# A change to a kernel

A Trainium2 kernel in raw Bass. Each change is traced through the code before it is run; then its result is given, and at the end why.

## The inputs

From the reference program:

~~~python
kernel_name = 'mk_gnn_preln_d1_gnn_r8_4a04e2'
_drawn_inputs = setup_inputs
def setup_inputs(seed: int=0):
    np.random.seed(seed)
    _w = jnp.asarray
    def _rec_inputs():
        import jax
        import jax.numpy as jnp
        _gk = jax.random.key(seed)
        x = -0.0003713 + 1 * jax.random.normal(jax.random.fold_in(_gk, 1), (12500, 128), jnp.float32)
        src = jax.random.randint(jax.random.fold_in(_gk, 2), (200000,), 0, 12500, jnp.int32)
        dst = jnp.minimum((12500 * jax.random.uniform(jax.random.fold_in(_gk, 3), (200000,)) ** 2.0).astype(jnp.int32), 99999)
        _o = jnp.argsort(dst, stable=True)
        src = src[_o]
        dst = dst[_o]
        edge_type_4 = jax.random.randint(jax.random.fold_in(_gk, 12), (200000,), 0, 4, jnp.int32)
        return (x, src, dst, edge_type_4)
    x, src, dst, edge_type_4 = _rec_inputs()
    def _L0_gnn_setup():
        import jax, jax.numpy as jnp
        import numpy as np
        N_NODES = 12500
        N_EDGES = 75000
        IN_FEATS = 128
        OUT_FEATS = 128
        N_ETYPES = 4
        key = jax.random.key(seed)
        k_x, k_ei, k_et, k_w, k_b = jax.random.split(key, 5)
        x = jax.random.normal(k_x, (N_NODES, IN_FEATS), dtype=jnp.float32)
        edge_index = jax.random.randint(k_ei, (2, N_EDGES), 0, N_NODES, dtype=jnp.int64)
        edge_types = jax.random.randint(k_et, (N_EDGES,), 0, N_ETYPES, dtype=jnp.int64)
        W = jax.random.normal(k_w, (N_ETYPES, IN_FEATS, OUT_FEATS), dtype=jnp.float32) * (1.0 / np.sqrt(IN_FEATS))
        b = jax.random.normal(k_b, (N_ETYPES, OUT_FEATS), dtype=jnp.float32) * 0.01
        return {'x': x, 'edge_index': edge_index, 'edge_types': edge_types, 'W': W, 'b': b}
    _L0_gnn_all = _L0_gnn_setup()
    _L0_gnn_in = {k: v for k, v in _L0_gnn_all.items() if k in ('W', 'b')}
    del _L0_gnn_all
    return {'x': x, 'src': src, 'dst': dst, 'edge_type_4': edge_type_4, 'L0_gnn_W': _L0_gnn_in['W'], 'L0_gnn_b': _L0_gnn_in['b']}
def setup_inputs(seed=0):
    import zlib
    import numpy as np
    out = dict(_drawn_inputs(seed))
    spreads = {}
    factors = {'L0_gnn_b': 2.754}
    for name, (base, spread) in spreads.items():
        noise = np.random.default_rng([zlib.crc32(name.encode()), seed]).standard_normal(out[name].shape)
        drawn = base * np.exp(spread * noise) if base else spread * noise
        out[name] = jnp.asarray(drawn.astype(out[name].dtype))
    for name, factor in factors.items():
        out[name] = (out[name] * factor).astype(out[name].dtype)
    return out
~~~

## The kernel

This version passes the check below. Parts that the changes do not touch are left out, as marked.

~~~python
import concourse.bass as bass
import numpy as np
from concourse import mybir
F32 = mybir.dt.float32
I32 = mybir.dt.int32
ALU = mybir.AluOpType
ACT = mybir.ActivationFunctionType
AX = mybir.AxisListType
P = 128
EPS = 1e-5
SB_TILES = 8
SLOTS = 5
BANKS = 4
LAG = 3
EARLY_SBS = 15
EARLY_ROUNDS = 2
GROUP = 14
STATS_STEPS = 7
STORE_TILES = (14, 28, 42, 56, 70, 84, 94)
Y_SLOTS = 7
def gnn_program(nc, x, src, dst, etype, w, b, out, table):
    n_nodes, d = x.shape
    n_edges = src.shape[0]
    n_types = w.shape[0]
    ydim = n_types * d
    node_tiles = -(-n_nodes // P)
    full_node_tiles = n_nodes // P
    node_tail = n_nodes - full_node_tiles * P
# ... lines 29 to 31 left out
    groups = node_tiles // GROUP
    full_chunks = full_edge_tiles // P
    tail_rows = full_edge_tiles - full_chunks * P
    chunks = 2 * groups
    sb_per_chunk = P // SB_TILES
    full_sbs = edge_tiles // SB_TILES
    last_tiles = edge_tiles - full_sbs * SB_TILES
    rounds = (full_sbs - EARLY_SBS) // SLOTS
    early_tiles = EARLY_SBS * SB_TILES
    pad_dst = node_tiles * P - 1
    type_step = 1 << pad_dst.bit_length()
    assert d == P and n_types * P == 512 and node_tiles % GROUP == 0 and GROUP % Y_SLOTS == 0 and GROUP % 2 == 0
    assert BANKS == LAG + 1 and SLOTS > LAG
    assert rounds * SLOTS + EARLY_SBS == full_sbs and last_tiles and edge_tail and node_tail
    assert full_node_tiles % GROUP == GROUP - 1 and full_chunks < chunks and early_tiles <= P and pad_dst >= n_nodes and n_types * type_step < 1 << 24
    def sb(name, shape, dt=F32):
        return nc.alloc_sbuf_tensor(name, shape, dt)
    def ps(name, shape):
        return nc.alloc_psum_tensor(name, shape, F32)
    def sem(name):
        return nc.alloc_semaphore(name)
    acc = sb("acc", [P, node_tiles, d])
    table_row = sb("table_row", [P, chunks, P], I32)
    dst_col = sb("dst_col", [P, chunks, P])
    ident = sb("ident", [P, P])
    node_iota = sb("node_iota", [P, P])
    tile_base = sb("tile_base", [P, node_tiles])
    key_iota = sb("key_iota", [P, n_types, P])
    w_sb = sb("w_sb", [d, n_types, d])
    eps = sb("eps", [P, 1])
    lists = sb("lists", [P, 3 * chunks, P], I32)
# ... lines 63 to 67 left out
    lohi_sb = sb("lohi_sb", [chunks, 2, sb_per_chunk], I32)
    ranges_by_chunk = sb("ranges_by_chunk", [chunks, sb_per_chunk, 4], I32)
    ranges = sb("ranges", [1, chunks, sb_per_chunk * 4], I32)
    order = sb("order", [1, full_sbs + 1])
    store_after = sb("store_after", [1, len(STORE_TILES)], I32)
    bias = sb("bias", [P, ydim])
    stats = sb("stats", [P, GROUP, 6])
# ... lines 75 to 86 left out
    early_x = sb("early_x", [P, early_tiles, d])
# ... lines 88 to 96 left out
    early_onehot = stage[:, key_end:key_end + SB_TILES * P].rearrange("p (t n) -> p t n", n=P)
# ... lines 98 to 100 left out
    h_sums = bias[:, :].rearrange("f (t n) -> f t n", n=P)
    edge_counts = sb("edge_counts", [P, P])
    b_rows = sb("b_rows", [P, d])
    own_messages = sb("messages", [P, SLOTS - 1, SB_TILES, d])
    own_onehot = sb("onehot", [P, SB_TILES, P])
    assert d == P and SLOTS * SB_TILES <= 3 * chunks
    shared = [lists[:, k * SB_TILES:(k + 1) * SB_TILES, :].bitcast(F32) for k in range(SLOTS)]
    messages = [own_messages[:, k, :, :] for k in range(SLOTS - 1)] + [shared[SLOTS - 1]]
    onehots = [own_onehot[:, :, :]] + shared[0:SLOTS - 1]
    ps_y = ps("ps_y", [P, 2, 512])
    ps_sum = ps("ps_sum", [P, BANKS, 512])
    ps_t = ps_sum[:, BANKS - 2:BANKS, :]
    ps_i = ps("ps_i", [P, 4, P])
    ps_node = ps("ps_node", [P, P])
    ps_key = ps_i[:, :, :].rearrange("p t n -> p (t n)")
    loaded_src0 = sem("loaded_src0")
    loaded_first = sem("loaded_first")
    loaded_edges = sem("loaded_edges")
# ... lines 119 to 123 left out
    consts = sem("consts")
    own_steps = sem("own_steps")
# ... lines 126 to 135 left out
    lohi_transposed = sem("lohi_transposed")
    ranges_made = sem("ranges_made")
    ranges_ready = sem("ranges_ready")
    stats_taken = sem("stats_taken")
    mean_var_ready = sem("mean_var_ready")
    std_ready = sem("std_ready")
    rstd_ready = sem("rstd_ready")
    norm_ready = sem("norm_ready")
    h_ready = sem("h_ready")
# ... lines 145 to 159 left out
    e_used = sem("e_used")
# ... lines 161 to 163 left out
    onehot_ready = [sem(f"onehot_ready{half}") for half in range(2)]
    first_half_done = sem("first_half_done")
    pair_done = sem("pair_done")
    pair_added = sem("pair_added")
    store_after_ready = sem("store_after_ready")
    sbs_passed = sem("sbs_passed")
    stored = sem("stored")
    flat_ranges = ranges[:, :, :].rearrange("p c s -> p (c s)")
    flat_rows = table_row[:, :, :].rearrange("p c t -> p (c t)")
    flat_dst = dst_col[:, :, :].rearrange("p c t -> p (c t)")
    flat_acc = acc[:, :, :].rearrange("p n f -> p (n f)")
# ... lines 175 to 180 left out
    max_pairs = full_sbs * node_tiles + node_tiles
    def halves(tiles):
        return (0, -(-tiles // 2)), (-(-tiles // 2), tiles)
    def wait(eng, signal, value):
        if not isinstance(value, int) or value > 0:
            eng.wait_ge(signal, value)
    def load_range(eng, s):
        regs = [eng.alloc_register(f"{eng.engine.name}_{n}_{nc.next_id()}") for n in ("lo", "hi")]
        eng.reg_load(regs, flat_ranges[0:1, bass.ds(s * 4, 2)])
        return (eng.snap(regs[0], min_val=0, max_val=node_tiles - 1),
                eng.snap(regs[1], min_val=1, max_val=node_tiles), regs)
    def counter(eng, name, start=0):
        reg = eng.alloc_register(f"{eng.engine.name}_{name}")
        eng.reg_mov(reg, start)
        return reg, lambda: eng.snap(reg, min_val=start, max_val=max_pairs + start)
    def groups_of(eng, group):
        group(0, False)
        with eng.Fori(1, groups - 1) as g:
            group(g, False)
        group(groups - 1, True)
    with nc.Block() as block:
        @block.sync
        def _(sp):
# ... lines 204 to 220 left out
            def sp_group(g, tiles):
                if tiles:
                    wait(sp, loaded_x_rest, g * 16)
                    at = (g + 2) * GROUP
                    sp.dma_start(flat_acc[:, bass.ds(at * d, tiles * d)].rearrange("p (n f) -> p n f", f=d),
                                 x[bass.ds(at * P, tiles * P), :].rearrange("(n p) f -> p n f", p=P)).then_inc(loaded_x_rest, 16)
                for i in range(GROUP):
                    n = g * GROUP + i
                    sp.wait_ge(y_ready, n + 3)
                    sp.dma_start(table[bass.ds(n * P, P), :], y[:, i % Y_SLOTS, :]).then_inc(y_stored[i % Y_SLOTS], 16)
# ... lines 231 to 234 left out
            with sp.Fori(groups - 2, groups) as g:
                sp_group(g, 0)
            sp.wait_ge(ranges_made, 1)
            sp.dma_start(ranges[:, :, :], ranges_by_chunk[:, :, :].rearrange("c s k -> c (s k)")).then_inc(ranges_ready, 16)
            sp.wait_ge(store_after_ready, 1)
            at = 0
            for n, end in enumerate(STORE_TILES):
                last_touched = sp.value_load(store_after[0:1, n:n + 1], min_val=0, max_val=full_sbs + 1)
                sp.wait_ge(sbs_passed, last_touched + LAG)
                sp.dma_start(out[at * P:end * P, :].rearrange("(n p) f -> p n f", p=P), acc[:, at:end, :]).then_inc(stored, 16)
                at = end
            sp.wait_ge(sbs_passed, full_sbs + 1 + LAG)
            sp.dma_start(out[at * P:full_node_tiles * P, :].rearrange("(n p) f -> p n f", p=P),
                         acc[:, at:full_node_tiles, :]).then_inc(stored, 16)
            sp.dma_start(out[full_node_tiles * P:n_nodes, :], acc[0:node_tail, full_node_tiles, :]).then_inc(stored, 16)
            sp.wait_ge(stored, (len(STORE_TILES) + 2) * 16)
        @block.gpsimd
        def _(pool):
# ... lines 253 to 258 left out
            pool.iota(tile_base[:, :], pattern=[[P, node_tiles]], base=0, channel_multiplier=0,
                      allow_small_or_imprecise_dtypes=True).then_inc(consts, 1)
            pool.iota(key_iota[:, :, :], pattern=[[type_step, n_types], [1, P]], base=0, channel_multiplier=0,
                      allow_small_or_imprecise_dtypes=True).then_inc(consts, 1)
            run = EARLY_ROUNDS * SLOTS
            mixed = EARLY_SBS * (run + 1)
            for part, pattern, base in ((order[:, 0:EARLY_SBS], [[run + 1, EARLY_SBS]], run + 1),
                                        (order[:, EARLY_SBS:mixed].rearrange("p (i m) -> p i m", m=run),
                                         [[run + 1, EARLY_SBS], [1, run]], 1),
                                        (order[:, mixed:full_sbs + 1], [[1, full_sbs + 1 - mixed]], mixed + 1)):
                pool.iota(part, pattern=pattern, base=base, channel_multiplier=0,
                          allow_small_or_imprecise_dtypes=True).then_inc(consts, 1)
            pool.wait_ge(early_cols, 1)
            for t in range(early_tiles):
                pool.indirect_dma_start(early_x[:, t, :], None, x,
                                        bass.IndirectOffsetOnAxis(ap=src_col[:, t:t + 1], axis=0)).then_inc(early_gathered, 16)
            for k in range(Y_SLOTS):
                pool.wait_ge(y_stored[k], 16 * node_tiles // Y_SLOTS)
# ... lines 277 to 290 left out
        def _(act):
# ... lines 292 to 335 left out
            with act.Fori(0, EARLY_SBS) as i:
# ... lines 337 to 340 left out
                for t in range(SB_TILES):
                    nc.scalar.activation(e_h[:, t, :], flat_early[:, bass.ds((i * SB_TILES + t) * d, d)], ACT.Relu,
                                         bias=e_shift[:, t:t + 1], scale=e_rstd[:, t:t + 1]).then_inc(e_h_ready, 1)
                lo, hi, regs = load_range(act, i)
                with act.Fori(lo, hi):
                    p = pair()
                    act.wait_ge(key_onehot_free, p * (SB_TILES // 2) + (SB_TILES // 2 + 2))
                    nc.scalar.copy(h_sums[:, :, :], ps_y[:, 0, :].rearrange("f (t n) -> f t n", n=P))
                    nc.scalar.copy(edge_counts[:, :], ps_y[:, 1, 0:P]).then_inc(h_sums_ready, 1)
# ... lines 350 to 353 left out
        def _(dve):
# ... lines 355 to 424 left out
                    if i in index_steps:
                        index_to_f32(g, index_steps.index(i))
            groups_of(dve, dve_group)
            dve.wait_ge(lohi_transposed, 2)
            for m, op in enumerate((ALU.min, ALU.max)):
                nc.vector.tensor_reduce(lohi_sb[:, m, :], ps_t[0:chunks, m, 0:P].rearrange("c (s t) -> c s t", t=SB_TILES),
                                        AX.X, op).then_inc(own_steps, 1)
            nc.vector.memset(ranges_by_chunk[:, :, :], 0).then_inc(own_steps, 1)
            dve.wait_ge(own_steps, 3)
            nc.vector.tensor_scalar(lohi_sb[:, :, :], lohi_sb[:, :, :], P.bit_length() - 1, None,
                                    ALU.arith_shift_right).then_inc(own_steps, 1)
            dve.wait_ge(own_steps, 4)
            nc.vector.tensor_copy(ranges_by_chunk[:, :, 0], lohi_sb[:, 0, :]).then_inc(own_steps, 1)
            dve.wait_ge(own_steps, 5)
            nc.vector.tensor_scalar_add(ranges_by_chunk[:, :, 1], lohi_sb[:, 1, :], 1.0).then_inc(ranges_made, 1)
            nc.vector.memset(type_mask[:, :, :], 0.0).then_inc(own_steps, 1)
            nc.vector.memset(ps_sum[:, :, 0:d], 0.0).then_inc(pair_added, 1)
            dve.wait_ge(early_transposed, 2)
            nc.vector.tensor_copy(type_col[:, :], ps_i[:, 0, 0:early_tiles]).then_inc(own_steps, 1)
            dve.wait_ge(own_steps, 7)
            dve.wait_ge(index_cols, groups + 1)
            dve.wait_ge(consts, 8)
            nc.vector.scalar_tensor_tensor(out=key_col[:, :], in0=type_col[:, :], scalar=float(type_step),
                                           in1=dst_col[:, 0, 0:early_tiles], op0=ALU.mult, op1=ALU.add).then_inc(own_steps, 1)
            nc.vector.tensor_copy(ps_node[:, :], node_iota[:, :]).then_inc(iotas_in_psum, 1)
            nc.vector.tensor_copy(ps_key, key_iota[:, :, :].rearrange("p t n -> p (t n)")).then_inc(iotas_in_psum, 1)
            dve.wait_ge(own_steps, 8)
            dve.wait_ge(ranges_ready, 16)
            for k in range(Y_SLOTS):
                dve.wait_ge(y_stored[k], 16 * node_tiles // Y_SLOTS)
            los = flat_ranges.rearrange("p (s k) -> p s k", k=4)[:, 0:full_sbs + 1, 0]
            for n, end in enumerate(STORE_TILES):
                nc.vector.scalar_tensor_tensor(out=last_touch[:, n, :], in0=los, scalar=float(end), in1=order[:, :],
                                               op0=ALU.is_lt, op1=ALU.mult).then_inc(own_steps, 1)
            dve.wait_ge(own_steps, 8 + len(STORE_TILES))
            nc.vector.tensor_reduce(store_after[:, :], last_touch[:, :, :], AX.X, ALU.max).then_inc(store_after_ready, 1)
            dve.wait_ge(early_gathered, 16 * early_tiles)
            dve.sem_inc(key_onehot_free, 2)
            dve.wait_ge(iotas_in_psum, 2)
            pair_reg, pair = counter(dve, "pair", 1)
            p_reg, early_count = counter(dve, "early_pair")
            needed_reg = dve.alloc_register("dve_pairs_needed")
            tile_regs = [counter(dve, f"tile_{n}_before")[0] for n in range(1, LAG + 1)]
            def add_sums(q, tile_reg, ahead=0):
                tile = dve.snap(tile_reg, min_val=0, max_val=node_tiles - 1)
                dve.wait_ge(pair_added, q + ahead)
                dve.wait_ge(pair_done, q + ahead)
                at = flat_acc[:, bass.ds(tile * d, d)]
                return nc.vector.tensor_tensor(at, at, ps_sum[:, bass.ds((q + (1 + ahead)) % BANKS, 1), 0:d], ALU.add)
            def superblock(s, home, tiles, early=False):
                lo, hi, regs = load_range(dve, s)
                dve.reg_mov(needed_reg, 1)
                with dve.Fori(lo, hi) as j:
                    q = pair()
                    needed = dve.snap(needed_reg, min_val=1, max_val=max_pairs + LAG)
                    for half, (a, z) in enumerate(halves(tiles)):
                        dve.wait_ge(pair_done if half else first_half_done, needed)
                        nc.vector.scalar_tensor_tensor(
                            out=home[:, a:z, :],
                            in0=ps_node[:, :].unsqueeze(1).broadcast_to([P, z - a, P]),
                            scalar=tile_base[:, bass.ds(j, 1)],
                            in1=flat_dst[:, bass.ds(s * SB_TILES + a, z - a)].unsqueeze(2).broadcast_to([P, z - a, P]),
                            op0=ALU.add, op1=ALU.is_equal).then_inc(onehot_ready[half], 1)
                    if early:
                        p = early_count()
                        for u in range(tiles // 2):
                            dve.wait_ge(key_onehot_free, p * (tiles // 2) + (u + 1))
                            nc.vector.scalar_tensor_tensor(
                                out=key_onehot[:, u % 2, :, :],
                                in0=ps_key.unsqueeze(1).broadcast_to([P, 2, ydim]),
                                scalar=tile_base[:, bass.ds(j, 1)],
                                in1=key_col[:, bass.ds(s * SB_TILES + 2 * u, 2)].unsqueeze(2).broadcast_to([P, 2, ydim]),
                                op0=ALU.add, op1=ALU.is_equal).then_inc(key_onehot_ready, 1)
                        dve.reg_add(p_reg, p_reg, 1)
                    add_sums(q, tile_regs[LAG - 1]).then_inc(pair_added, 1)
                    for n in range(LAG - 1, 0, -1):
                        dve.reg_mov(tile_regs[n], tile_regs[n - 1])
                    dve.reg_mov(tile_regs[0], j)
                    dve.reg_add(needed_reg, pair_reg, LAG)
                    dve.reg_add(pair_reg, pair_reg, 1)
                dve.wait_ge(pair_added, pair())
                dve.sem_inc(sbs_passed, 1)
                for r in regs:
                    dve.free_register(r)
            def early_rows(i):
                for t in range(SB_TILES):
                    nc.vector.bn_stats(e_stats[:, t, :], flat_early[:, bass.ds((i * SB_TILES + t) * d, d)]).then_inc(e_stats_taken, 1)
                dve.wait_ge(e_stats_taken, (i + 1) * SB_TILES)
                dve.wait_ge(e_used, i + 1)
                nc.vector.tensor_tensor(
                    type_mask[:, :, 0:n_types], node_iota[:, 0:n_types].unsqueeze(1).broadcast_to([P, SB_TILES, n_types]),
                    type_col[:, bass.ds(i * SB_TILES, SB_TILES)].unsqueeze(2).broadcast_to([P, SB_TILES, n_types]),
                    ALU.is_equal).then_inc(e_mask_ready, 1)
                for t in range(SB_TILES):
                    nc.vector.bn_aggr(e_mean_var[:, t, :], e_stats[:, t, :]).then_inc(e_mean_var_ready, 1)
            def early_norm(i):
                dve.wait_ge(e_std_ready, i + 1)
                nc.vector.reciprocal(e_rstd[:, :], e_std[:, :]).then_inc(e_rstd_ready, 1)
                dve.wait_ge(e_rstd_ready, i + 1)
                nc.vector.scalar_tensor_tensor(out=e_shift[:, :], in0=e_mean_var[:, :, 0], scalar=-1.0,
                                               in1=e_rstd[:, :], op0=ALU.mult, op1=ALU.mult).then_inc(e_norm_ready, 1)
            with dve.Fori(0, EARLY_SBS) as i:
                s = EARLY_SBS + i * (EARLY_ROUNDS * SLOTS)
                for m in range(EARLY_ROUNDS * SLOTS):
                    superblock(s + m, onehots[m % SLOTS], SB_TILES)
                    if m == LAG:
                        early_rows(i)
                    elif m == 2 * LAG:
                        early_norm(i)
                superblock(i, early_onehot, SB_TILES, early=True)
            with dve.Fori(EARLY_SBS * EARLY_ROUNDS, rounds) as i:
                for k in range(SLOTS):
                    superblock(EARLY_SBS + i * SLOTS + k, onehots[k], SB_TILES)
            superblock(full_sbs, onehots[0], last_tiles)
            last = pair()
            for n in range(LAG):
                add_sums(last, tile_regs[LAG - 1 - n], n).then_inc(pair_added, 1)
            dve.wait_ge(pair_added, last + LAG)
            dve.sem_inc(sbs_passed, LAG)
        @block.tensor
        def _(pe):
# ... lines 546 to 589 left out
            def pairs_done_since(signal):
                pe.wait_ge(pair_done, pe.snap(first_reg, min_val=1, max_val=max_pairs + 1) + (LAG - 1))
                pe.sem_inc(signal, 1)
            def superblock(s, k, tiles, needed, frees):
                lo, hi, regs = load_range(pe, s)
                pe.reg_mov(first_reg, pair_reg)
                with pe.Fori(lo, hi):
                    q = pair()
                    pe.wait_ge(gathered[k], needed)
                    pe.wait_ge(pair_added, q)
                    for half, (a, z) in enumerate(halves(tiles)):
                        pe.wait_ge(onehot_ready[half], q)
                        for t in range(a, z):
                            ins = nc.tensor.matmul(ps_sum[:, bass.ds(q % BANKS, 1), 0:d], onehots[k][:, t, :],
                                                   messages[k][:, t, :], start=(t == 0), stop=(t == tiles - 1))
                        ins.then_inc(pair_done if half else first_half_done, 1)
                    pe.reg_add(pair_reg, pair_reg, 1)
                if frees is not None:
                    pairs_done_since(slot_free[frees])
                for r in regs:
                    pe.free_register(r)
            def early_superblock(i):
                lo, hi, regs = load_range(pe, i)
                pe.reg_mov(first_reg, pair_reg)
                with pe.Fori(lo, hi):
                    q, p = pair(), early_count()
                    pe.wait_ge(e_mask_ready, i + 1)
                    for half, (a, z) in enumerate(halves(SB_TILES)):
                        pe.wait_ge(onehot_ready[half], q)
                        for t in range(a, z):
                            ins = nc.tensor.matmul(ps_y[:, 1, 0:P], type_mask[:, t, :], early_onehot[:, t, :],
                                                   start=(t == 0), stop=(t == SB_TILES - 1))
                        if half == 0:
                            ins.then_inc(first_half_done, 1)
                    pe.wait_ge(e_h_ready, (i + 1) * SB_TILES)
                    for u in range(SB_TILES // 2):
                        pe.wait_ge(key_onehot_ready, p * (SB_TILES // 2) + (u + 1))
                        for t in range(2):
                            ins = nc.tensor.matmul(ps_y[:, 0, :], e_h[:, 2 * u + t, :], key_onehot[:, u % 2, t, :],
                                                   start=(u == 0 and t == 0), stop=(u == SB_TILES // 2 - 1 and t == 1))
                        ins.then_inc(key_onehot_free, 1)
                    pe.wait_ge(pair_added, q)
                    pe.wait_ge(h_sums_ready, p + 1)
                    for t in range(n_types):
                        nc.tensor.matmul(ps_sum[:, bass.ds(q % BANKS, 1), 0:d], h_sums[:, t, :], w_sb[:, t, :],
                                         start=(t == 0), stop=False)
                    nc.tensor.matmul(ps_sum[:, bass.ds(q % BANKS, 1), 0:d], edge_counts[:, :], b_rows[:, :],
                                     start=False, stop=True).then_inc(pair_done, 1)
                    pe.reg_add(pair_reg, pair_reg, 1)
                    pe.reg_add(p_reg, p_reg, 1)
                pairs_done_since(slot_free[SLOTS - 1])
                pe.sem_inc(e_used, 1)
                for r in regs:
                    pe.free_register(r)
            def table_round(i, first_frees):
                for k in range(SLOTS):
                    superblock(EARLY_SBS + i * SLOTS + k, k, SB_TILES, (i + 1) * (16 * SB_TILES), k - 1 if k else first_frees)
            with pe.Fori(0, EARLY_SBS) as i:
                for m in range(EARLY_ROUNDS):
                    table_round(i * EARLY_ROUNDS + m, SLOTS - 1 if m else None)
                early_superblock(i)
            table_round(EARLY_SBS * EARLY_ROUNDS, None)
            with pe.Fori(EARLY_SBS * EARLY_ROUNDS + 1, rounds) as i:
                table_round(i, SLOTS - 1)
            superblock(full_sbs, 0, last_tiles, rounds * 16 * SB_TILES + 16 * last_tiles, None)
_INS = ["x", "src", "dst", "edge_type_4", "L0_gnn_W", "L0_gnn_b"]
def kernel(**inputs):
    import concourse.bacc as _bacc
    from concourse.bass_utils import run_bass_kernel_spmd as _run
    nc = _bacc.Bacc("TRN2", target_bir_lowering=False, num_devices=1)
    arrays, args = {}, []
    for name in _INS:
        a = np.ascontiguousarray(inputs[name])
        arrays[f"in_{name}"] = a
        args.append(nc.dram_tensor(f"in_{name}", a.shape, mybir.dt.from_np(a.dtype), kind="ExternalInput").ap())
    n_nodes, d = inputs["x"].shape
    n_types = inputs["L0_gnn_W"].shape[0]
    args.append(nc.dram_tensor("out", (n_nodes, d), F32, kind="ExternalOutput").ap())
    rows = -(-n_nodes // P) * P
    args.append(nc.dram_tensor("message_table", (rows, n_types * d), F32).ap())
    gnn_program(nc, *args)
    r = _run(nc, [arrays], core_ids=[0])
    return r.results[0]["out"]
~~~

## The check

Each version is built for the chip and then run in the instruction-level simulator with its race detector on. The run must end, and the outputs must be finite and agree with the reference within bounds. A version can fail by a data race, a semaphore race, a deadlock, NaN or inf, wrong values, a read of memory that it has not written, or a refusal by the build. The simulator fills memory that was never written with NaN and refuses most reads of bytes that still belong to an earlier tile.

## Change 1, to the kernel above

~~~diff
--- before.py
+++ after.py
@@ -18,6 +18,8 @@
 STATS_STEPS = 7
 STORE_TILES = (14, 28, 42, 56, 70, 84, 94)
 Y_SLOTS = 7
+OWN_ROUNDS = 2
+TURN = 4
 def gnn_program(nc, x, src, dst, etype, w, b, out, table):
     n_nodes, d = x.shape
     n_edges = src.shape[0]
@@ -38,6 +40,8 @@
     last_tiles = edge_tiles - full_sbs * SB_TILES
     rounds = (full_sbs - EARLY_SBS) // SLOTS
     early_tiles = EARLY_SBS * SB_TILES
+    window_rounds = rounds - OWN_ROUNDS
+    own_sbs = OWN_ROUNDS * SLOTS + 1
     pad_dst = node_tiles * P - 1
     type_step = 1 << pad_dst.bit_length()
     assert d == P and n_types * P == 512 and node_tiles % GROUP == 0 and GROUP % Y_SLOTS == 0 and GROUP % 2 == 0
@@ -50,7 +54,8 @@
         return nc.alloc_psum_tensor(name, shape, F32)
     def sem(name):
         return nc.alloc_semaphore(name)
-    acc = sb("acc", [P, node_tiles, d])
+    assert EARLY_SBS * EARLY_ROUNDS < window_rounds and node_tiles <= early_tiles and d == P
+    acc = sb("acc", [P, node_tiles + 1, d])
     table_row = sb("table_row", [P, chunks, P], I32)
     dst_col = sb("dst_col", [P, chunks, P])
     ident = sb("ident", [P, P])
@@ -68,6 +73,14 @@
     lohi_sb = sb("lohi_sb", [chunks, 2, sb_per_chunk], I32)
     ranges_by_chunk = sb("ranges_by_chunk", [chunks, sb_per_chunk, 4], I32)
     ranges = sb("ranges", [1, chunks, sb_per_chunk * 4], I32)
+    flat_lists = lists[:, :, :].rearrange("p c n -> p (c n)")
+    sbs = chunks * sb_per_chunk
+    shared_words = SLOTS * SB_TILES * P
+    all_ranges = flat_lists[:, 0:sbs * 4]
+    window_lo = flat_lists[:, shared_words:shared_words + sbs].bitcast(F32)
+    window_base = flat_lists[:, shared_words + sbs:shared_words + sbs + SLOTS + 1].bitcast(F32)
+    assert sbs * 4 <= shared_words and shared_words + sbs + SLOTS + 1 <= 3 * chunks * P
+    ranges_row = nc.dram_tensor("ranges_row", (1, sbs * 4), I32).ap()
     order = sb("order", [1, full_sbs + 1])
     store_after = sb("store_after", [1, len(STORE_TILES)], I32)
     bias = sb("bias", [P, ydim])
@@ -103,7 +116,6 @@
     b_rows = sb("b_rows", [P, d])
     own_messages = sb("messages", [P, SLOTS - 1, SB_TILES, d])
     own_onehot = sb("onehot", [P, SB_TILES, P])
-    assert d == P and SLOTS * SB_TILES <= 3 * chunks
     shared = [lists[:, k * SB_TILES:(k + 1) * SB_TILES, :].bitcast(F32) for k in range(SLOTS)]
     messages = [own_messages[:, k, :, :] for k in range(SLOTS - 1)] + [shared[SLOTS - 1]]
     onehots = [own_onehot[:, :, :]] + shared[0:SLOTS - 1]
@@ -112,6 +124,7 @@
     ps_t = ps_sum[:, BANKS - 2:BANKS, :]
     ps_i = ps("ps_i", [P, 4, P])
     ps_node = ps("ps_node", [P, P])
+    x_rows = early_x[:, 0:node_tiles, :]
     ps_key = ps_i[:, :, :].rearrange("p t n -> p (t n)")
     loaded_src0 = sem("loaded_src0")
     loaded_first = sem("loaded_first")
@@ -136,6 +149,16 @@
     lohi_transposed = sem("lohi_transposed")
     ranges_made = sem("ranges_made")
     ranges_ready = sem("ranges_ready")
+    ranges_written = sem("ranges_written")
+    ranges_everywhere = sem("ranges_everywhere")
+    windows_ready = sem("windows_ready")
+    base_made = sem("base_made")
+    acc_cleared = sem("acc_cleared")
+    last_window_added = sem("last_window_added")
+    windows_summed = sem("windows_summed")
+    x_reloaded = sem("x_reloaded")
+    tiles_turned = sem("tiles_turned")
+    tiles_made = sem("tiles_made")
     stats_taken = sem("stats_taken")
     mean_var_ready = sem("mean_var_ready")
     std_ready = sem("std_ready")
@@ -189,6 +212,10 @@
         eng.reg_load(regs, flat_ranges[0:1, bass.ds(s * 4, 2)])
         return (eng.snap(regs[0], min_val=0, max_val=node_tiles - 1),
                 eng.snap(regs[1], min_val=1, max_val=node_tiles), regs)
+    def load_windows(eng, s):
+        regs = [eng.alloc_register(f"{eng.engine.name}_{n}_{nc.next_id()}") for n in ("first", "windows")]
+        eng.reg_load(regs, flat_ranges[0:1, bass.ds(s * 4 + 2, 2)])
+        return regs[0], eng.snap(regs[1], min_val=1, max_val=node_tiles), regs
     def counter(eng, name, start=0):
         reg = eng.alloc_register(f"{eng.engine.name}_{name}")
         eng.reg_mov(reg, start)
@@ -236,14 +263,24 @@
                 sp_group(g, 0)
             sp.wait_ge(ranges_made, 1)
             sp.dma_start(ranges[:, :, :], ranges_by_chunk[:, :, :].rearrange("c s k -> c (s k)")).then_inc(ranges_ready, 16)
+            sp.dma_start(ranges_row.rearrange("a (c m) -> (a c) m", c=chunks), ranges_by_chunk[:, :, :].rearrange("c s k -> c (s k)")
+                         ).then_inc(ranges_written, 16)
+            sp.wait_ge(ranges_written, 16)
+            sp.dma_start(all_ranges, ranges_row.broadcast_to([P, sbs * 4])).then_inc(ranges_everywhere, 16)
+            sp.wait_ge(e_used, EARLY_SBS + 1)
+            for at in range(0, node_tiles, GROUP):
+                tiles = min(GROUP, full_node_tiles - at)
+                sp.dma_start(x_rows[:, at:at + tiles, :], x[at * P:(at + tiles) * P, :].rearrange("(n p) f -> p n f", p=P)
+                             ).then_inc(x_reloaded, 16)
+            sp.dma_start(x_rows[0:node_tail, full_node_tiles, :], x[full_node_tiles * P:n_nodes, :]).then_inc(x_reloaded, 16)
             sp.wait_ge(store_after_ready, 1)
             at = 0
             for n, end in enumerate(STORE_TILES):
-                last_touched = sp.value_load(store_after[0:1, n:n + 1], min_val=0, max_val=full_sbs + 1)
-                sp.wait_ge(sbs_passed, last_touched + LAG)
+                last_touched = sp.value_load(store_after[0:1, n:n + 1], min_val=0, max_val=own_sbs)
+                sp.wait_ge(sbs_passed, last_touched + (1 + LAG))
                 sp.dma_start(out[at * P:end * P, :].rearrange("(n p) f -> p n f", p=P), acc[:, at:end, :]).then_inc(stored, 16)
                 at = end
-            sp.wait_ge(sbs_passed, full_sbs + 1 + LAG)
+            sp.wait_ge(sbs_passed, own_sbs + 1 + LAG)
             sp.dma_start(out[at * P:full_node_tiles * P, :].rearrange("(n p) f -> p n f", p=P),
                          acc[:, at:full_node_tiles, :]).then_inc(stored, 16)
             sp.dma_start(out[full_node_tiles * P:n_nodes, :], acc[0:node_tail, full_node_tiles, :]).then_inc(stored, 16)
@@ -260,14 +297,10 @@
                       allow_small_or_imprecise_dtypes=True).then_inc(consts, 1)
             pool.iota(key_iota[:, :, :], pattern=[[type_step, n_types], [1, P]], base=0, channel_multiplier=0,
                       allow_small_or_imprecise_dtypes=True).then_inc(consts, 1)
-            run = EARLY_ROUNDS * SLOTS
-            mixed = EARLY_SBS * (run + 1)
-            for part, pattern, base in ((order[:, 0:EARLY_SBS], [[run + 1, EARLY_SBS]], run + 1),
-                                        (order[:, EARLY_SBS:mixed].rearrange("p (i m) -> p i m", m=run),
-                                         [[run + 1, EARLY_SBS], [1, run]], 1),
-                                        (order[:, mixed:full_sbs + 1], [[1, full_sbs + 1 - mixed]], mixed + 1)):
-                pool.iota(part, pattern=pattern, base=base, channel_multiplier=0,
-                          allow_small_or_imprecise_dtypes=True).then_inc(consts, 1)
+            first_own = full_sbs + 1 - own_sbs
+            pool.memset(order[:, 0:first_own], 0.0).then_inc(consts, 1)
+            pool.iota(order[:, first_own:full_sbs + 1], pattern=[[1, own_sbs]], base=1, channel_multiplier=0,
+                      allow_small_or_imprecise_dtypes=True).then_inc(consts, 1)
             pool.wait_ge(early_cols, 1)
             for t in range(early_tiles):
                 pool.indirect_dma_start(early_x[:, t, :], None, x,
@@ -341,8 +374,8 @@
                 for t in range(SB_TILES):
                     nc.scalar.activation(e_h[:, t, :], flat_early[:, bass.ds((i * SB_TILES + t) * d, d)], ACT.Relu,
                                          bias=e_shift[:, t:t + 1], scale=e_rstd[:, t:t + 1]).then_inc(e_h_ready, 1)
-                lo, hi, regs = load_range(act, i)
-                with act.Fori(lo, hi):
+                first, windows, regs = load_windows(act, i)
+                with act.Fori(0, windows):
                     p = pair()
                     act.wait_ge(key_onehot_free, p * (SB_TILES // 2) + (SB_TILES // 2 + 2))
                     nc.scalar.copy(h_sums[:, :, :], ps_y[:, 0, :].rearrange("f (t n) -> f t n", n=P))
@@ -425,30 +458,38 @@
                     if i in index_steps:
                         index_to_f32(g, index_steps.index(i))
             groups_of(dve, dve_group)
+            dve.wait_ge(h_ready, node_tiles)
+            nc.vector.memset(acc[:, :, :], 0.0).then_inc(acc_cleared, 1)
             dve.wait_ge(lohi_transposed, 2)
             for m, op in enumerate((ALU.min, ALU.max)):
                 nc.vector.tensor_reduce(lohi_sb[:, m, :], ps_t[0:chunks, m, 0:P].rearrange("c (s t) -> c s t", t=SB_TILES),
                                         AX.X, op).then_inc(own_steps, 1)
             nc.vector.memset(ranges_by_chunk[:, :, :], 0).then_inc(own_steps, 1)
             dve.wait_ge(own_steps, 3)
+            nc.vector.tensor_copy(ranges_by_chunk[:, :, 2], lohi_sb[:, 0, :]).then_inc(own_steps, 1)
+            nc.vector.tensor_tensor(ranges_by_chunk[:, :, 3], lohi_sb[:, 1, :], lohi_sb[:, 0, :], ALU.subtract).then_inc(own_steps, 1)
+            dve.wait_ge(own_steps, 5)
             nc.vector.tensor_scalar(lohi_sb[:, :, :], lohi_sb[:, :, :], P.bit_length() - 1, None,
                                     ALU.arith_shift_right).then_inc(own_steps, 1)
-            dve.wait_ge(own_steps, 4)
+            nc.vector.tensor_scalar(ranges_by_chunk[:, :, 3], ranges_by_chunk[:, :, 3], P.bit_length() - 1, None,
+                                    ALU.arith_shift_right).then_inc(own_steps, 1)
+            dve.wait_ge(own_steps, 7)
             nc.vector.tensor_copy(ranges_by_chunk[:, :, 0], lohi_sb[:, 0, :]).then_inc(own_steps, 1)
-            dve.wait_ge(own_steps, 5)
-            nc.vector.tensor_scalar_add(ranges_by_chunk[:, :, 1], lohi_sb[:, 1, :], 1.0).then_inc(ranges_made, 1)
+            nc.vector.tensor_scalar_add(ranges_by_chunk[:, :, 1], lohi_sb[:, 1, :], 1.0).then_inc(own_steps, 1)
+            dve.wait_ge(own_steps, 9)
+            nc.vector.tensor_scalar_add(ranges_by_chunk[:, :, 3], ranges_by_chunk[:, :, 3], 1.0).then_inc(ranges_made, 1)
             nc.vector.memset(type_mask[:, :, :], 0.0).then_inc(own_steps, 1)
             nc.vector.memset(ps_sum[:, :, 0:d], 0.0).then_inc(pair_added, 1)
             dve.wait_ge(early_transposed, 2)
             nc.vector.tensor_copy(type_col[:, :], ps_i[:, 0, 0:early_tiles]).then_inc(own_steps, 1)
-            dve.wait_ge(own_steps, 7)
+            dve.wait_ge(own_steps, 11)
             dve.wait_ge(index_cols, groups + 1)
-            dve.wait_ge(consts, 8)
+            dve.wait_ge(consts, 7)
             nc.vector.scalar_tensor_tensor(out=key_col[:, :], in0=type_col[:, :], scalar=float(type_step),
                                            in1=dst_col[:, 0, 0:early_tiles], op0=ALU.mult, op1=ALU.add).then_inc(own_steps, 1)
             nc.vector.tensor_copy(ps_node[:, :], node_iota[:, :]).then_inc(iotas_in_psum, 1)
             nc.vector.tensor_copy(ps_key, key_iota[:, :, :].rearrange("p t n -> p (t n)")).then_inc(iotas_in_psum, 1)
-            dve.wait_ge(own_steps, 8)
+            dve.wait_ge(own_steps, 12)
             dve.wait_ge(ranges_ready, 16)
             for k in range(Y_SLOTS):
                 dve.wait_ge(y_stored[k], 16 * node_tiles // Y_SLOTS)
@@ -456,35 +497,54 @@
             for n, end in enumerate(STORE_TILES):
                 nc.vector.scalar_tensor_tensor(out=last_touch[:, n, :], in0=los, scalar=float(end), in1=order[:, :],
                                                op0=ALU.is_lt, op1=ALU.mult).then_inc(own_steps, 1)
-            dve.wait_ge(own_steps, 8 + len(STORE_TILES))
+            dve.wait_ge(own_steps, 12 + len(STORE_TILES))
             nc.vector.tensor_reduce(store_after[:, :], last_touch[:, :, :], AX.X, ALU.max).then_inc(store_after_ready, 1)
+            dve.wait_ge(ranges_everywhere, 16)
+            nc.vector.tensor_copy(window_lo, all_ranges.rearrange("p (s k) -> p s k", k=4)[:, :, 2]).then_inc(windows_ready, 1)
             dve.wait_ge(early_gathered, 16 * early_tiles)
             dve.sem_inc(key_onehot_free, 2)
+            dve.wait_ge(windows_ready, 1)
+            dve.wait_ge(acc_cleared, 1)
             dve.wait_ge(iotas_in_psum, 2)
             pair_reg, pair = counter(dve, "pair", 1)
             p_reg, early_count = counter(dve, "early_pair")
             needed_reg = dve.alloc_register("dve_pairs_needed")
-            tile_regs = [counter(dve, f"tile_{n}_before")[0] for n in range(1, LAG + 1)]
-            def add_sums(q, tile_reg, ahead=0):
-                tile = dve.snap(tile_reg, min_val=0, max_val=node_tiles - 1)
+            column_reg, _ = counter(dve, "column")
+            column_regs = [counter(dve, f"column_{n}_before")[0] for n in range(1, LAG + 1)]
+            def add_sums(q, before, ahead=0):
+                column = dve.snap(before, min_val=0, max_val=node_tiles * P - 1)
                 dve.wait_ge(pair_added, q + ahead)
                 dve.wait_ge(pair_done, q + ahead)
-                at = flat_acc[:, bass.ds(tile * d, d)]
+                at = flat_acc[:, bass.ds(column, P)]
                 return nc.vector.tensor_tensor(at, at, ps_sum[:, bass.ds((q + (1 + ahead)) % BANKS, 1), 0:d], ALU.add)
-            def superblock(s, home, tiles, early=False):
-                lo, hi, regs = load_range(dve, s)
+            def pairs_needed():
+                return dve.snap(needed_reg, min_val=1, max_val=max_pairs + LAG)
+            def make_onehot(s, home, tiles, base, needed):
+                for half, (a, z) in enumerate(halves(tiles)):
+                    dve.wait_ge(pair_done if half else first_half_done, needed)
+                    nc.vector.scalar_tensor_tensor(
+                        out=home[:, a:z, :],
+                        in0=ps_node[:, :].unsqueeze(1).broadcast_to([P, z - a, P]),
+                        scalar=base,
+                        in1=flat_dst[:, bass.ds(s * SB_TILES + a, z - a)].unsqueeze(2).broadcast_to([P, z - a, P]),
+                        op0=ALU.add, op1=ALU.is_equal).then_inc(onehot_ready[half], 1)
+            def next_pair(q):
+                add_sums(q, column_regs[LAG - 1]).then_inc(pair_added, 1)
+                for n in range(LAG - 1, 0, -1):
+                    dve.reg_mov(column_regs[n], column_regs[n - 1])
+                dve.reg_mov(column_regs[0], column_reg)
+                dve.reg_add(needed_reg, pair_reg, LAG)
+                dve.reg_add(pair_reg, pair_reg, 1)
+            def superblock(s, home, base_at, tiles, early=False):
+                first, windows, regs = load_windows(dve, s)
+                dve.reg_mov(column_reg, first)
                 dve.reg_mov(needed_reg, 1)
-                with dve.Fori(lo, hi) as j:
-                    q = pair()
-                    needed = dve.snap(needed_reg, min_val=1, max_val=max_pairs + LAG)
-                    for half, (a, z) in enumerate(halves(tiles)):
-                        dve.wait_ge(pair_done if half else first_half_done, needed)
-                        nc.vector.scalar_tensor_tensor(
-                            out=home[:, a:z, :],
-                            in0=ps_node[:, :].unsqueeze(1).broadcast_to([P, z - a, P]),
-                            scalar=tile_base[:, bass.ds(j, 1)],
-                            in1=flat_dst[:, bass.ds(s * SB_TILES + a, z - a)].unsqueeze(2).broadcast_to([P, z - a, P]),
-                            op0=ALU.add, op1=ALU.is_equal).then_inc(onehot_ready[half], 1)
+                with dve.Fori(0, windows) as j:
+                    q, needed = pair(), pairs_needed()
+                    base = window_base[:, base_at:base_at + 1]
+                    nc.vector.tensor_tensor(base, window_lo[:, bass.ds(s, 1)], tile_base[:, bass.ds(j, 1)], ALU.add).then_inc(base_made, 1)
+                    dve.wait_ge(base_made, q)
+                    make_onehot(s, home, tiles, base, needed)
                     if early:
                         p = early_count()
                         for u in range(tiles // 2):
@@ -492,20 +552,46 @@
                             nc.vector.scalar_tensor_tensor(
                                 out=key_onehot[:, u % 2, :, :],
                                 in0=ps_key.unsqueeze(1).broadcast_to([P, 2, ydim]),
-                                scalar=tile_base[:, bass.ds(j, 1)],
+                                scalar=base,
                                 in1=key_col[:, bass.ds(s * SB_TILES + 2 * u, 2)].unsqueeze(2).broadcast_to([P, 2, ydim]),
                                 op0=ALU.add, op1=ALU.is_equal).then_inc(key_onehot_ready, 1)
                         dve.reg_add(p_reg, p_reg, 1)
-                    add_sums(q, tile_regs[LAG - 1]).then_inc(pair_added, 1)
-                    for n in range(LAG - 1, 0, -1):
-                        dve.reg_mov(tile_regs[n], tile_regs[n - 1])
-                    dve.reg_mov(tile_regs[0], j)
-                    dve.reg_add(needed_reg, pair_reg, LAG)
-                    dve.reg_add(pair_reg, pair_reg, 1)
+                    next_pair(q)
+                    dve.reg_add(column_reg, column_reg, P)
+                for r in regs:
+                    dve.free_register(r)
+            def own_superblock(s, home, tiles):
+                lo, hi, regs = load_range(dve, s)
+                dve.reg_mov(needed_reg, 1)
+                with dve.Fori(lo, hi) as j:
+                    q = pair()
+                    make_onehot(s, home, tiles, tile_base[:, bass.ds(j, 1)], pairs_needed())
+                    dve.reg_mul(column_reg, j, P)
+                    next_pair(q)
                 dve.wait_ge(pair_added, pair())
                 dve.sem_inc(sbs_passed, 1)
                 for r in regs:
                     dve.free_register(r)
+            def finish_windows():
+                last = pair()
+                for n in range(LAG):
+                    column = dve.snap(column_regs[LAG - 1 - n], min_val=0, max_val=node_tiles * P - 1)
+                    dve.wait_ge(pair_done, last + n)
+                    dve.wait_ge(pair_added, last)
+                    wait(dve, last_window_added, n)
+                    at = flat_acc[:, bass.ds(column, P)]
+                    nc.vector.tensor_tensor(at, at, ps_sum[:, bass.ds((last + (1 + n)) % BANKS, 1), 0:d], ALU.add).then_inc(last_window_added, 1)
+                dve.wait_ge(last_window_added, LAG)
+                nc.vector.memset(ps_sum[:, :, 0:d], 0.0).then_inc(windows_summed, 1)
+                dve.wait_ge(x_reloaded, (groups + 1) * 16)
+                for c, at in enumerate(range(0, node_tiles, TURN)):
+                    end = min(at + TURN, node_tiles)
+                    dve.wait_ge(tiles_turned, end)
+                    nc.vector.tensor_tensor(acc[:, at:end, :], x_rows[:, at:end, :],
+                                            ps_y[:, c % 2, 0:(end - at) * P].rearrange("p (n f) -> p n f", f=d), ALU.add).then_inc(tiles_made, 1)
+                dve.wait_ge(windows_summed, 1)
+                dve.wait_ge(tiles_made, -(-node_tiles // TURN))
+                dve.sem_inc(sbs_passed, 1)
             def early_rows(i):
                 for t in range(SB_TILES):
                     nc.vector.bn_stats(e_stats[:, t, :], flat_early[:, bass.ds((i * SB_TILES + t) * d, d)]).then_inc(e_stats_taken, 1)
@@ -526,19 +612,23 @@
             with dve.Fori(0, EARLY_SBS) as i:
                 s = EARLY_SBS + i * (EARLY_ROUNDS * SLOTS)
                 for m in range(EARLY_ROUNDS * SLOTS):
-                    superblock(s + m, onehots[m % SLOTS], SB_TILES)
+                    superblock(s + m, onehots[m % SLOTS], m % SLOTS, SB_TILES)
                     if m == LAG:
                         early_rows(i)
                     elif m == 2 * LAG:
                         early_norm(i)
-                superblock(i, early_onehot, SB_TILES, early=True)
-            with dve.Fori(EARLY_SBS * EARLY_ROUNDS, rounds) as i:
+                superblock(i, early_onehot, SLOTS, SB_TILES, early=True)
+            with dve.Fori(EARLY_SBS * EARLY_ROUNDS, window_rounds) as i:
                 for k in range(SLOTS):
-                    superblock(EARLY_SBS + i * SLOTS + k, onehots[k], SB_TILES)
-            superblock(full_sbs, onehots[0], last_tiles)
+                    superblock(EARLY_SBS + i * SLOTS + k, onehots[k], k, SB_TILES)
+            finish_windows()
+            with dve.Fori(window_rounds, rounds) as i:
+                for k in range(SLOTS):
+                    own_superblock(EARLY_SBS + i * SLOTS + k, onehots[k], SB_TILES)
+            own_superblock(full_sbs, onehots[0], last_tiles)
             last = pair()
             for n in range(LAG):
-                add_sums(last, tile_regs[LAG - 1 - n], n).then_inc(pair_added, 1)
+                add_sums(last, column_regs[LAG - 1 - n], n).then_inc(pair_added, 1)
             dve.wait_ge(pair_added, last + LAG)
             dve.sem_inc(sbs_passed, LAG)
         @block.tensor
@@ -590,8 +680,12 @@
             def pairs_done_since(signal):
                 pe.wait_ge(pair_done, pe.snap(first_reg, min_val=1, max_val=max_pairs + 1) + (LAG - 1))
                 pe.sem_inc(signal, 1)
-            def superblock(s, k, tiles, needed, frees):
-                lo, hi, regs = load_range(pe, s)
+            def superblock(s, k, tiles, needed, frees, own):
+                if own:
+                    lo, hi, regs = load_range(pe, s)
+                else:
+                    first, hi, regs = load_windows(pe, s)
+                    lo = 0
                 pe.reg_mov(first_reg, pair_reg)
                 with pe.Fori(lo, hi):
                     q = pair()
@@ -600,8 +694,11 @@
                     for half, (a, z) in enumerate(halves(tiles)):
                         pe.wait_ge(onehot_ready[half], q)
                         for t in range(a, z):
-                            ins = nc.tensor.matmul(ps_sum[:, bass.ds(q % BANKS, 1), 0:d], onehots[k][:, t, :],
-                                                   messages[k][:, t, :], start=(t == 0), stop=(t == tiles - 1))
+                            still, moves = messages[k][:, t, :], onehots[k][:, t, :]
+                            if own:
+                                still, moves = moves, still
+                            ins = nc.tensor.matmul(ps_sum[:, bass.ds(q % BANKS, 1), 0:d], still, moves,
+                                                   start=(t == 0), stop=(t == tiles - 1))
                         ins.then_inc(pair_done if half else first_half_done, 1)
                     pe.reg_add(pair_reg, pair_reg, 1)
                 if frees is not None:
@@ -609,9 +706,9 @@
                 for r in regs:
                     pe.free_register(r)
             def early_superblock(i):
-                lo, hi, regs = load_range(pe, i)
+                first, windows, regs = load_windows(pe, i)
                 pe.reg_mov(first_reg, pair_reg)
-                with pe.Fori(lo, hi):
+                with pe.Fori(0, windows):
                     q, p = pair(), early_count()
                     pe.wait_ge(e_mask_ready, i + 1)
                     for half, (a, z) in enumerate(halves(SB_TILES)):
@@ -631,9 +728,9 @@
                     pe.wait_ge(pair_added, q)
                     pe.wait_ge(h_sums_ready, p + 1)
                     for t in range(n_types):
-                        nc.tensor.matmul(ps_sum[:, bass.ds(q % BANKS, 1), 0:d], h_sums[:, t, :], w_sb[:, t, :],
+                        nc.tensor.matmul(ps_sum[:, bass.ds(q % BANKS, 1), 0:d], w_sb[:, t, :], h_sums[:, t, :],
                                          start=(t == 0), stop=False)
-                    nc.tensor.matmul(ps_sum[:, bass.ds(q % BANKS, 1), 0:d], edge_counts[:, :], b_rows[:, :],
+                    nc.tensor.matmul(ps_sum[:, bass.ds(q % BANKS, 1), 0:d], b_rows[:, :], edge_counts[:, :],
                                      start=False, stop=True).then_inc(pair_done, 1)
                     pe.reg_add(pair_reg, pair_reg, 1)
                     pe.reg_add(p_reg, p_reg, 1)
@@ -641,17 +738,26 @@
                 pe.sem_inc(e_used, 1)
                 for r in regs:
                     pe.free_register(r)
-            def table_round(i, first_frees):
+            def table_round(i, first_frees, own=False):
                 for k in range(SLOTS):
-                    superblock(EARLY_SBS + i * SLOTS + k, k, SB_TILES, (i + 1) * (16 * SB_TILES), k - 1 if k else first_frees)
+                    superblock(EARLY_SBS + i * SLOTS + k, k, SB_TILES, (i + 1) * (16 * SB_TILES), k - 1 if k else first_frees, own)
+            def turn_tiles():
+                pe.wait_ge(windows_summed, 1)
+                for n in range(node_tiles):
+                    wait(pe, tiles_made, n // TURN - 1)
+                    nc.tensor.transpose(ps_y[:, n // TURN % 2, n % TURN * P:(n % TURN + 1) * P], acc[:, n, :], ident[:, :]
+                                        ).then_inc(tiles_turned, 1)
             with pe.Fori(0, EARLY_SBS) as i:
                 for m in range(EARLY_ROUNDS):
                     table_round(i * EARLY_ROUNDS + m, SLOTS - 1 if m else None)
                 early_superblock(i)
             table_round(EARLY_SBS * EARLY_ROUNDS, None)
-            with pe.Fori(EARLY_SBS * EARLY_ROUNDS + 1, rounds) as i:
+            with pe.Fori(EARLY_SBS * EARLY_ROUNDS + 1, window_rounds) as i:
                 table_round(i, SLOTS - 1)
-            superblock(full_sbs, 0, last_tiles, rounds * 16 * SB_TILES + 16 * last_tiles, None)
+            turn_tiles()
+            with pe.Fori(window_rounds, rounds) as i:
+                table_round(i, SLOTS - 1, True)
+            superblock(full_sbs, 0, last_tiles, rounds * 16 * SB_TILES + 16 * last_tiles, None, True)
 _INS = ["x", "src", "dst", "edge_type_4", "L0_gnn_W", "L0_gnn_b"]
 def kernel(**inputs):
     import concourse.bacc as _bacc
~~~

### Trace

**Step 1, the diff in order.**
- `OWN_ROUNDS`, `TURN`, `window_rounds`, `own_sbs`: constants. `acc` gains one tile.
- `all_ranges`, `window_lo`, `window_base`: views inside `lists`. `ranges_row`: DRAM. `x_rows`: view of `early_x`.
- Ten semaphores and `load_windows`.
- SP: DRAM round trip of the ranges, x reload, new store thresholds.
- Pool: `order` made by a memset and an iota.
- ACT: early loop count from `windows`.
- DVE: `acc` cleared, fields 2 and 3 of the ranges, window superblocks, `finish_windows`, own superblocks.
- PE: operands swapped, `turn_tiles`, then own rounds.

**Step 2, sizes.** 12500 nodes give `node_tiles` 98, `groups` 7, `chunks` 14, `node_tail` 84. 200000 edges give 1563 tiles, `full_sbs` 195, `last_tiles` 3, `rounds` 36. So `window_rounds` is 34, `own_sbs` 11 and `sbs` 224. The views: 896 words for `all_ranges`; `shared_words` 5120; 5120 + 224 + 6 = 5350, within 5376. SBUF grows by 512 bytes per partition.

**Step 3, are `own_steps` counts right?** Two reduces and a memset give 3; copy and subtract 5; two shifts 7; fields 0 and 1 give 9; `type_mask` 10, `type_col` 11, `key_col` 12, seven `last_touch` 19. The waits 3, 5, 7, 9, 11, 12 and 12 + 7 match. The shift of `lohi_sb` follows the wait for 5, so its readers have finished. Field 3 is `((hi - lo) >> 7) + 1`, at least 1. `ranges_made` comes after every field.

**Step 4, `consts`.** The old total was 8 with three `order` iotas; two producers now make 7, and `dve.wait_ge(consts, 7)` agrees. `first_own` is 185, which equals 15 + 34 * 5, and `order` there runs 1..11.

**Step 5, does a window leave `acc`?** The column is lo + 128j, at most hi, which is at most 12543. The slice then ends at 12671, and 99 * 128 is 12672. The extra tile holds the overhang, and the memset covers it.

**Step 6, clearing `acc`.** `dve.wait_ge(h_ready, node_tiles)` precedes the memset. Its increments sit in left-out ACT lines, `make_h` among them; a count per tile fits the name, but the lines are not visible. `acc_cleared` is waited on before the first add.

**Step 7, may SP overwrite `lists` with `all_ranges`?** The DMA waits `ranges_made` and `ranges_written`, so it follows `lohi_transposed` 2 and all of `dve_group` up to there. Words 0..895 are the first seven blocks of `lists`. DVE waits for `early_transposed` 2 and for `index_cols` only after `ranges_made`. Whether PE still reads those blocks then depends on left-out PE code and on the list order. This remains open, with no visible failure. On the later side, `window_lo` is copied after `ranges_everywhere`, and `windows_ready` is waited on before `onehots[1]` (words 0..1023) is written. `messages[4]` covers 4096..5119, clear of both views.

**Step 8, `base`.** One `base_made` per window pair, numbered from 1, so `wait_ge(base_made, q)` orders the scalar read after the write; the Trainium skill says a DVE read-after-write without this is stale. Can the next window of the same superblock overwrite the column while the previous `scalar_tensor_tensor` still uses it? It is the same engine's queue, which the Trainium skill calls strict FIFO, but that alone is issue order. The skill's drain account says the next op does not start until the pipe empties, yet warns that this is no visibility fence for reads of new data. Here an old read precedes a new write, which an operation that has emptied its pipe has already done. Density near the end (8 edges per node, 1024 edges per superblock) makes two windows occasional. A small residual risk.

**Step 9, key values.** n + base is at most 12543 + 127, below `type_step` 16384, so types cannot mix.

**Step 10, swapped matmuls.** Messages [edge, feature] as stationary and one-hot [edge, node] as moving give [feature, node]. `w_sb` [in, out] with `h_sums` [in, node] gives [out, node]; `b_rows` with `edge_counts` likewise. Added at columns of `acc`, this is a transposed sum. Own rounds swap back to [node, feature].

**Step 11, `finish_windows` numbers.** Let L be the next pair. The adds take banks (L + 1 + n) % 4, pairs L-3, L-2, L-1, with columns from registers 2, 1, 0. `pair_done` must start with LAG of credit for the old `add_sums` to hold; on that count L + n is exactly that pair done. `pair_added` is L after L-1 pairs plus the memset. `last_window_added` chains the overlapping adds. The second memset zeroes all four banks after the wait for 3.

**Step 12, does PE start own pair L early?** `pair_added` is already L, but `turn_tiles` stands first and waits `windows_summed`. DVE's first three own adds use stale window columns with zero banks, changing nothing. Could they race with a store? The first store waits at least 1 + LAG = 4 on `sbs_passed`: the finish plus three own superblocks, hence at least three adds done.

**Step 13, turning.** 98 transposes, four to a bank, 25 chunks. PE for c = 2 waits `tiles_made` 1; DVE for c = 24 waits `tiles_turned` 98. PE and DVE touch alternate banks. `tiles_made` writes only tiles whose transposes have completed. ACT's old reads of `ps_y` are closed by `pe.wait_ge(h_sums_ready, p + 1)`.

**Step 14, x reload.** `e_used` reaches 16 given the first credit that `early_rows(0)` already needs. Does it prove early reads finished? `pairs_done_since` waits only for earlier pairs. But PE passed `e_h_ready` for 15 * 8, and ACT's activations follow the statistics and the gathers that DVE waited for. Seven DMAs plus the tail are 8 * 16 = 128. Partitions 84..127 of tile 97 hold gathered x, finite, never stored.

**Step 15, stores and progress.** `sbs_passed` ends at 1 + 11 + 3 = 15, equal to `own_sbs + 1 + LAG`. For touch index k the wait k + 4 implies k own superblocks and three later adds. SP's `e_used` wait depends on no later SP action; DVE's `x_reloaded` wait depends on SP, which is past it. No cycle appears.

**Step 16, weighing.** No printed line shows a fault. The riskiest new access is the `all_ranges` DMA into `lists`, ordered by `ranges_made` for what is visible, with any PE readers unseen; next is the reuse of a `base` column. The `acc` overlay and ordering are closed by `windows_summed` and `tiles_made`. The forecast is a pass.

Verdict before the run: it passes the check (chance of passing: 72 in 100).

### Result

The version passed the check. It also gave the right result on a Trainium2 chip.

## Why change 1 passed

A near version failed with a data race:

~~~text
RaceCondition: Single-core race (core 0)
READ(acc) without proper synchronization with prior op WRITE(acc) which is DVE instruction #1456, but this READ is only synchronized with DVE instructions through #1453.
Prior Instruction I-7972 : DVE TensorTensor out=[dt.float32@acc_set:R[DVE_tmp_7975][[12672, 128], [1, 128]]] in=[dt.float32@acc_set:R[DVE_tmp_7975][[12672, 128], [1, 128]], dt.float32@ps_sum_set:R[DVE_tmp_7985][[2048, 128], [1, 128]]] op=AluOpType.add  update:S[pair_added]++1
[cut]
~~~

From that version to this one:

~~~diff
--- before.py
+++ after.py
@@ -578,8 +578,8 @@
                     column = dve.snap(column_regs[LAG - 1 - n], min_val=0, max_val=node_tiles * P - 1)
                     dve.wait_ge(pair_done, last + n)
+                    dve.wait_ge(pair_added, last)
                     wait(dve, last_window_added, n)
                     at = flat_acc[:, bass.ds(column, P)]
                     nc.vector.tensor_tensor(at, at, ps_sum[:, bass.ds((last + (1 + n)) % BANKS, 1), 0:d], ALU.add).then_inc(last_window_added, 1)
-                dve.wait_ge(pair_added, last)
                 dve.wait_ge(last_window_added, LAG)
                 nc.vector.memset(ps_sum[:, :, 0:d], 0.0).then_inc(windows_summed, 1)
~~~

The easiest place to break is the hand-over in `finish_windows`. The last `next_pair` before it adds pair L-4 into `acc`, where L is `last`; the first add there takes pair L-3 from `ps_sum` into a slice that can overlap, since windows start at arbitrary columns. Only `pair_added` reports that earlier write. It stands at L after the memset and L-1 pairs, so `dve.wait_ge(pair_added, last)` ahead of the adds completes it. `wait(dve, last_window_added, n)` then chains the three adds.

The near version has the same wait below the loop. There it comes after the adds, so it does not protect them. Its message names an unprotected write to `acc` by a `TensorTensor` with `update:S[pair_added]++1`, instruction #1456, while the read is ordered only through #1453. The reader's line is cut; it is likely the first `finish_windows` add, because the two after it wait for it through `last_window_added` and every add outside that loop that follows a pair waits on `pair_added` in `add_sums`.

The kernel before change 1 ended in `add_sums`, whose `dve.wait_ge(pair_added, q + ahead)` covered this. The rule is in the message, and the Trainium skill's VectorE page agrees: the drain does not make a same-engine read after write safe. The near version on a chip: not run.

The trace in hindsight. The forecast was right. Step 11 decided it with "`pair_added` is L after L-1 pairs plus the memset", which recounts correctly; but it never says that the wait, placed before the adds, orders the in-flight add of pair L-4, and step 16 ranks `all_ranges` riskiest.

Step 8 is false at "the next op does not start until the pipe empties": the same VectorE page adds that a next op that is not held starts earlier, and no printed wait holds the rewrite of `base` for that one-hot. Its 8 edges per node is right.

Steps 6, 7 and 14 lean on left-out lines (`make_h`, PE code that might read `lists`, the first `e_used` credit). The pass settles these for the simulator, and the chip gave the right result in its run.

To carry over. When a loop's accumulating adds are finished by separate code with a new semaphore, check that its first add waits on the loop's own semaphore, since the slices can overlap and engine order alone does not complete the earlier write.
